# Tail of the expert phase: last two weighting steps shared between the vector and scalar engines, and last-half outputs summed and stored per token tile

A Trainium2 kernel in raw Bass, reviewed for correctness before it was run.

## The reference

~~~python
import numpy as np
import jax
import jax.numpy as jnp
def _softmax(x, axis=-1):
    return jax.nn.softmax(x, axis=axis)
def _gelu(x):
    return jax.nn.gelu(x, approximate=True)
def _silu(x):
    return jax.nn.silu(x)
def _sigmoid(x):
    return jax.nn.sigmoid(x)
def _layernorm(x, axis=-1, eps=1e-05):
    m = jnp.mean(x, axis=axis, keepdims=True)
    v = jnp.var(x, axis=axis, keepdims=True)
    return (x - m) / jnp.sqrt(v + eps)
def _scatter_add(tgt, idx, src, axis=0):
    return tgt.at[idx].add(src)
def _segment_sum(src, seg, n):
    return jax.ops.segment_sum(src, seg, n)
kernel_name = 'mk_flamingo_gated_d1_seqx_r8_fd175f'
def setup_inputs(seed: int=0):
    np.random.seed(seed)
    _w = jnp.asarray
    def _rec_inputs():
        import jax
        import jax.numpy as jnp
        _rk = jax.random.key(seed)
        x = 7.22e-05 + 1 * jax.random.normal(jax.random.fold_in(_rk, 1), (8, 128, 256), jnp.float32)
        _lenS = 128 - jax.random.randint(jax.random.fold_in(_rk, 7), (8,), 0, max(1, 128 // 4) + 1, jnp.int32)
        _lenS2 = 128 - jax.random.randint(jax.random.fold_in(_rk, 8), (8,), 0, max(1, 128 // 4) + 1, jnp.int32)
        _ctx_2048P = jax.random.normal(jax.random.fold_in(_rk, 11), (8, 16, 256), jnp.float32)
        _ctx_2048c = jax.random.dirichlet(jax.random.fold_in(_rk, 511), 0.3 * jnp.ones((16,), jnp.float32), (8, 128))
        _ctx_2048t = jnp.einsum('bsk,bkd->bsd', _ctx_2048c, _ctx_2048P)
        _ctx_2048t = _ctx_2048t * jax.lax.rsqrt(jnp.mean(jnp.square(_ctx_2048t)) + 1e-12) * 0.953939
        ctx_2048 = 4.13588e-05 + 0.999923 * (_ctx_2048t + 0.3 * jax.random.normal(jax.random.fold_in(_rk, 611), (8, 128, 256), jnp.float32))
        _validS = jnp.arange(128)[None, :] < _lenS[:, None]
        _validS2 = jnp.arange(128)[None, :] < _lenS2[:, None]
        _causal = jnp.tril(jnp.ones((128, 128), dtype=bool))
        mask_SxS2_bc0 = jnp.logical_not(jnp.broadcast_to(_validS2[0:1, :], (128, 128)))
        mask_BxS2_bk0 = jnp.logical_not(jnp.broadcast_to(_validS2[:, :], (8, 128)))
        _g = jax.random.normal(jax.random.fold_in(_rk, 9001), (2, 1), jnp.float32)
        _g = jnp.sign(_g) * jnp.maximum(jnp.abs(_g), 1.0) + (_g == 0) * 1.0
        g_xattn = _g[0]
        g_ffn = _g[1]
        return (x, ctx_2048, mask_SxS2_bc0, mask_BxS2_bk0, g_xattn, g_ffn)
    x, ctx_2048, mask_SxS2_bc0, mask_BxS2_bk0, g_xattn, g_ffn = _rec_inputs()
    def _L0_xattn_setup():
        import jax, jax.numpy as jnp
        import numpy as np
        B, LQ, LKV = (4, 128, 128)
        HID, H, G = (256, 32, 8)
        HD = HID // H
        HPG = H // G
        key = jax.random.key(seed)
        ks = jax.random.split(key, 10)
        s = 0.02
        inp = {'X': jax.random.normal(ks[0], (B, LQ, HID), jnp.float32), 'encoder_output': jax.random.normal(ks[1], (B, LKV, HID), jnp.float32), 'causal_mask': jnp.triu(jnp.ones((LQ, LKV), bool), 1), 'padding_mask': jnp.zeros((B, LKV), bool).at[B // 2:, LKV - LKV // 4:].set(True), 'Wq': jax.random.normal(ks[2], (HID, HID), jnp.float32) * s, 'bq': jnp.zeros((HID,), jnp.float32), 'Wk': jax.random.normal(ks[3], (G * HD, HID), jnp.float32) * s, 'bk': jnp.zeros((G * HD,), jnp.float32), 'Wv': jax.random.normal(ks[4], (G * HD, HID), jnp.float32) * s, 'bv': jnp.zeros((G * HD,), jnp.float32), 'Wo': jax.random.normal(ks[5], (HID, HID), jnp.float32) * s, 'bo': jnp.zeros((HID,), jnp.float32)}
        return inp
    _L0_xattn_all = _L0_xattn_setup()
    _L0_xattn_in = {k: v for k, v in _L0_xattn_all.items() if k in ('Wq', 'bq', 'Wk', 'bk', 'Wv', 'bv', 'Wo', 'bo')}
    del _L0_xattn_all
    def _L0_ffn_setup():
        import jax, jax.numpy as jnp
        import numpy as np
        B, T, D, F, E, K = (2, 128, 256, 96, 16, 2)
        key = jax.random.key(seed)
        k0, k1, k2, k3, k4 = jax.random.split(key, 5)
        scale = 0.02
        return {'x': jax.random.normal(k0, (B, T, D), dtype=jnp.float32), 'router_w': jax.random.normal(k1, (D, E), dtype=jnp.float32) * scale, 'gate_w': jax.random.normal(k2, (E, D, F), dtype=jnp.float32) * scale, 'up_w': jax.random.normal(k3, (E, D, F), dtype=jnp.float32) * scale, 'down_w': jax.random.normal(k4, (E, F, D), dtype=jnp.float32) * scale}
    _L0_ffn_all = _L0_ffn_setup()
    _L0_ffn_in = {k: v for k, v in _L0_ffn_all.items() if k in ('router_w', 'gate_w', 'up_w', 'down_w')}
    del _L0_ffn_all
    return {'x': x, 'ctx_2048': ctx_2048, 'mask_SxS2_bc0': mask_SxS2_bc0, 'mask_BxS2_bk0': mask_BxS2_bk0, 'g_xattn': g_xattn, 'g_ffn': g_ffn, 'L0_xattn_Wq': _L0_xattn_in['Wq'], 'L0_xattn_bq': _L0_xattn_in['bq'], 'L0_xattn_Wk': _L0_xattn_in['Wk'], 'L0_xattn_bk': _L0_xattn_in['bk'], 'L0_xattn_Wv': _L0_xattn_in['Wv'], 'L0_xattn_bv': _L0_xattn_in['bv'], 'L0_xattn_Wo': _L0_xattn_in['Wo'], 'L0_xattn_bo': _L0_xattn_in['bo'], 'L0_ffn_router_w': _L0_ffn_in['router_w'], 'L0_ffn_gate_w': _L0_ffn_in['gate_w'], 'L0_ffn_up_w': _L0_ffn_in['up_w'], 'L0_ffn_down_w': _L0_ffn_in['down_w']}
def reference(x, ctx_2048, mask_SxS2_bc0, mask_BxS2_bk0, g_xattn, g_ffn, L0_xattn_Wq, L0_xattn_bq, L0_xattn_Wk, L0_xattn_bk, L0_xattn_Wv, L0_xattn_bv, L0_xattn_Wo, L0_xattn_bo, L0_ffn_router_w, L0_ffn_gate_w, L0_ffn_up_w, L0_ffn_down_w):
    import jax
    import jax.numpy as jnp
    def _L0_xattn_ref(X, encoder_output, causal_mask, padding_mask, Wq, bq, Wk, bk, Wv, bv, Wo, bo):
        import jax, jax.numpy as jnp
        import numpy as np
        B, LQ, LKV = (4, 128, 128)
        HID, H, G = (256, 32, 8)
        HD = HID // H
        HPG = H // G
        b = X.shape[0]
        q = X @ Wq.T + bq
        k = encoder_output @ Wk.T + bk
        v = encoder_output @ Wv.T + bv
        q = q.reshape(b, LQ, G, HPG, HD).transpose(0, 2, 3, 1, 4)
        k = k.reshape(b, LKV, G, HD).transpose(0, 2, 1, 3)
        v = v.reshape(b, LKV, G, HD).transpose(0, 2, 1, 3)
        scores = jnp.einsum('bgrqd,bgkd->bgrqk', q, k) / jnp.sqrt(jnp.float32(HD))
        scores = jnp.where(causal_mask[None, None, None, :, :], -jnp.inf, scores)
        scores = jnp.where(padding_mask[:, None, None, None, :], -jnp.inf, scores)
        w = jax.nn.softmax(scores, axis=-1)
        out = jnp.einsum('bgrqk,bgkd->bgrqd', w, v)
        out = out.reshape(b, H, LQ, HD).transpose(0, 2, 1, 3).reshape(b, LQ, HID)
        return out @ Wo.T + bo
    def _L0_ffn_ref(x, router_w, gate_w, up_w, down_w):
        import jax, jax.numpy as jnp
        import numpy as np
        B, T, D, F, E, K = (2, 128, 256, 96, 16, 2)
        scores = jnp.einsum('btd,de->bte', x, router_w).astype(jnp.float32)
        probs = jax.nn.softmax(scores, axis=-1)
        routing_weights, routing_idx = jax.lax.top_k(probs, K)
        routing_weights = routing_weights / jnp.sum(routing_weights, axis=-1, keepdims=True)
        routing_weights = routing_weights.astype(x.dtype)
        one_hot = jax.nn.one_hot(routing_idx, E, dtype=x.dtype)
        combine = jnp.einsum('btk,btke->bte', routing_weights, one_hot)
        g = jnp.einsum('btd,edf->ebtf', x, gate_w)
        u = jnp.einsum('btd,edf->ebtf', x, up_w)
        h = jax.nn.silu(g) * u
        expert_out = jnp.einsum('ebtf,efd->ebtd', h, down_w)
        out = jnp.einsum('ebtd,bte->btd', expert_out, combine)
        return out
    x = x + jnp.tanh(g_xattn[0]) * _L0_xattn_ref(_layernorm(x, axis=-1), ctx_2048, mask_SxS2_bc0, mask_BxS2_bk0, L0_xattn_Wq, L0_xattn_bq, L0_xattn_Wk, L0_xattn_bk, L0_xattn_Wv, L0_xattn_bv, L0_xattn_Wo, L0_xattn_bo)
    x = x + jnp.tanh(g_ffn[0]) * _L0_ffn_ref(_layernorm(x, axis=-1), L0_ffn_router_w, L0_ffn_gate_w, L0_ffn_up_w, L0_ffn_down_w)
    return x
_drawn_inputs = setup_inputs
def setup_inputs(seed=0):
    import zlib
    import numpy as np
    out = dict(_drawn_inputs(seed))
    spreads = {'L0_xattn_bq': (0.0, 0.8),
     'L0_xattn_bk': (0.0, 0.8),
     'L0_xattn_bv': (0.0, 0.296),
     'L0_xattn_bo': (0.0, 0.1)}
    factors = {'L0_xattn_Wq': 8.0,
     'L0_xattn_Wk': 8.0,
     'L0_ffn_router_w': 8.0,
     'L0_ffn_gate_w': 8.0,
     'L0_ffn_up_w': 8.0,
     'L0_ffn_down_w': 8.0}
    for name, (base, spread) in spreads.items():
        noise = np.random.default_rng([zlib.crc32(name.encode()), seed]).standard_normal(out[name].shape)
        drawn = base * np.exp(spread * noise) if base else spread * noise
        out[name] = jnp.asarray(drawn.astype(out[name].dtype))
    for name, factor in factors.items():
        out[name] = (out[name] * factor).astype(out[name].dtype)
    return out
~~~

## The kernel before

This version passed the check below.

Parts that the change does not touch are left out, as marked.

~~~python
import numpy as np
from contextlib import ExitStack
import concourse.bass as bass
from concourse import mybir
P = 128
NB = 8
L = 128
NT = NB * L
D = 256
DC = D // P
HD = 8
G = 8
R = 4
GH = G // 2
QR = GH * HD
NQ = 2
TH = NT // NQ
TPH = NB // NQ
E = 16
F = 96
EPS = 1e-5
BIG = float(2 ** 100)
SCALE = 1.0 / float(np.sqrt(np.float32(HD)))
VW = 32
KR = 3 * QR + 2 * G
SQ_BANK = (0, 1, 5)
KZ = 3
LEAD = 12
RAMP = (8, 9, 11, 13, 15, 17, 19)
CH = NB * G
FT = E * F // P
UL = 3
WR = 4
CR = 3
GUC = 2 * DC * P
C_ID, C_G, C_IOTA, C_EPS, C_MH, C_E, C_N = 0, 128, 144, 160, 168, 176, 180
# ... lines 37 to 41 left out
ALU = mybir.AluOpType
ACT = mybir.ActivationFunctionType
X = mybir.AxisListType.X
# ... lines 45 to 62 left out
def build(nc, x, ctx_in, m_qk, m_pad, g_x, g_f, Wq, bq, Wk, bk, Wv, bv, Wo, bo, Rw, Gw, Uw, Dw, consts, pick, out):
    es = ExitStack()
    with es:
        def sb(name, shape, dt=F32):
            return es.enter_context(nc.sbuf_tensor(name, shape, dt))
        def sem(name):
            return es.enter_context(nc.semaphore(name))
        cst = sb("cst", [P, C_N])
        ident = cst[:, C_ID:C_ID + P]
        ident_b = sb("ident_b", [P, P], BF16)
        x_sb = sb("x_sb", [P, NB, D])
        xb_sb = sb("xb_sb", [P, NB, D])
        c_sb = sb("c_sb", [P, NB, D])
# ... lines 76 to 79 left out
        NQW, NKW = DC * D, DC * P
# ... lines 81 to 88 left out
        NBC = 2 * R + 5
# ... lines 90 to 114 left out
        pT = sb("pT", [P, 2, G // 2, R * L])
        o_sb = sb("o_sb", [P, R * L])
        rden = sb("rden", [P, R, G])
        an = sb("an", [P, G, R, HD])
        aT = [sb(f"aT{i}", [P, DC, L], F32R) for i in range(2)]
        s16 = vT
        sn = sb("sn", [P, NB, E])
        top = sb("top", [P, NB, 8])
        topi = sb("topi", [P, NB, 8], U32)
        topf = sb("topf", [P, NB, 8])
        dif = sb("dif", [P, NB])
        e2 = sb("e2", [P, NB])
        den2 = sb("den2", [P, NB])
        inv2 = sb("inv2", [P, NB])
        w1 = sb("w1", [P, NB])
        w2 = sb("w2", [P, NB])
        cb1 = sb("cb1", [P, NB, E])
        cb2 = sb("cb2", [P, NB, E])
        comb = sb("comb", [P, NB, E])
        p_flat = pT[:].rearrange("p h j n -> p (h j n)")
        q_flat = q4[:].rearrange("p h r n -> p (h r n)")
        act_g = p_flat[:, 0:2 * TH].rearrange("p (s n) -> p s n", s=2)
        h_su = p_flat[:, 2 * TH:(2 + UL) * TH].rearrange("p (s n) -> p s n", s=UL)
        h_all = p_flat[:, (2 + UL) * TH:(3 + UL) * TH]
        hh = q_flat[:, 0:2 * TH].rearrange("p (s n) -> p s n", s=2)
        hl = q_flat[:, 2 * TH:4 * TH].rearrange("p (s n) -> p s n", s=2)
        comb_t = sb("comb_t", [E, NT])
        c_rep = w_t[:, 0:CR * TH].bitcast(F32).rearrange("p (s n) -> p s n", s=CR)
        zero = sb("zero", [P, 1])
        def gu_view(t, flat):
            return t[:].rearrange(flat)[:, 0:WR * GUC].rearrange("p (s m c f) -> p s m c f", s=WR, m=2, c=DC)
        raw_gu = gu_view(c_sb, "p b d -> p (b d)")
        w_gu = [gu_view(t, "p c n -> p (c n)") for t in cT]
        raw_d = padf[:, 0:WR * D].rearrange("p (s n) -> p s n", s=WR)
        w_d = [sb(f"w_d{i}", [P, WR, D], F32R) for i in range(2)]
        comb_d = nc.dram_tensor("comb_d", (E, NT), F32).ap()
        bank = [es.enter_context(nc.psum_tensor(f"bank{i}", [P, 512], F32)) for i in range(8)]
        d_cst, d_wkv, d_wq, d_wo, d_ctx, d_x, d_b, d_bo, d_mask, d_gate, d_rw = (
            sem(n) for n in ("d_cst", "d_wkv", "d_wq", "d_wo", "d_ctx", "d_x", "d_b", "d_bo", "d_mask", "d_gate",
                             "d_rw"))
        d_x0 = sem("d_x0")
        d_raw = [sem(f"d_raw{i}") for i in range(WR)]
        d_out = sem("d_out")
        pool_init = sem("pool_init")
        pool_step = sem("pool_step")
        mask_ok = sem("mask_ok")
        xb_ok = sem("xb_ok")
        kz_ok = sem("kz_ok")
        d_rep = [sem(f"d_rep{i}") for i in range(CR)]
        rep_used = sem("rep_used")
        d_comb = [sem(f"d_comb{h}") for h in range(NQ)]
        var_ok = sem("var_ok")
        rstd_ok = sem("rstd_ok")
        xn_ok = sem("xn_ok")
        brow_ok = sem("brow_ok")
        d_qn = [sem(f"d_qn{r}") for r in range(R)]
        d_qc = [sem(f"d_qc{h}") for h in range(NQ)]
        d_kd = [sem(f"d_kd{h}") for h in range(NQ)]
        near_hi = sem("near_hi")
        far_hi = sem("far_hi")
# ... lines 175 to 178 left out
        job_lo = sem("job_lo")
        q_lo = sem("q_lo")
        k_ok = sem("k_ok")
        v_ok = sem("v_ok")
        mt_ok = sem("mt_ok")
        s_done = sem("s_done")
        max_ok = sem("max_ok")
        m_parts = sem("m_parts")
        st_done = sem("st_done")
        p_done = sem("p_done")
        pv_done = sem("pv_done")
        o_ok = sem("o_ok")
        masks_f = sem("masks_f")
        rw_ok = sem("rw_ok")
        vec = sem("vec")
        tg_ok = sem("tg_ok")
        dif_ok, e2_ok, comb_ok = sem("dif_ok"), sem("e2_ok"), sem("comb_ok")
        w_ok = sem("w_ok")
        wd_ok = sem("wd_ok")
        g_done = sem("g_done")
        u_done = sem("u_done")
        u_free = sem("u_free")
        a_ok = sem("a_ok")
        h_ok = sem("h_ok")
        y_done = sem("y_done")
        fin_ok = sem("fin_ok")
        PHASE_A = [("wkv",), ("c", 0, 0), ("c", 0, 1), ("wq",), ("x", 0, 0), ("x", 0, 1), ("bias",), ("kv", 0),
                   ("q", 0, 0), ("q", 0, 1), ("MT", 0)]
        AT_SLOT = {("vn", 0): 0, ("c", 1, 0): 0, ("c", 1, 1): 1, ("kv", 1): 3, ("x", 1, 0): 7, ("x", 1, 1): 8,
                   ("q", 1, 0): 9, ("q", 1, 1): 10, ("wo",): 12, ("vn", 1): 16}
        NORM_SLOT = {}
        for b in range(NB):
            if b:
                AT_SLOT["MT", b] = G * b - 3
            at = {0: (10, 13, 15, 18, 19), NB - 1: (9, 11, 13, 15, 16)}.get(b, (10, 12, 14, 18, 19))
            for j, k in zip((("TO", b), ("AT", b), ("WO", b), None, ("YT", b)), at):
                if j:
                    AT_SLOT[j] = G * b + k
                else:
                    NORM_SLOT[b] = G * b + k
        ROUTE = {"SC": (48, 73), "SN": (49, 75), "best": (52, 76), "weights": (55, 77), "CT": (58, 79)}
        for k in ("SC", "SN", "CT"):
            for h in range(NQ):
                AT_SLOT[k, h] = ROUTE[k][h]
        ORDER = [(t, h) for h in range(NQ) for t in range(WR)] + [(t, h) for t in range(WR, FT) for h in range(NQ)]
        LASTN = {t: max(n for n, (u, _) in enumerate(ORDER) if u == t) for t in range(FT)}
        GATE_SLOT = 57
        UP_SLOT = {0: 64, 1: 66, 2: 70, 3: 74, 4: 77, 5: 80, 6: 81}
        WEIGH_SLOT = {0: 66, 1: 70, 2: 74, 3: 77, 4: 83}
        DOWN_SLOT = {0: 68, 1: 72, 2: 76, 3: 78}
        SLOTS = 84
        LATER = sorted(AT_SLOT, key=lambda j: AT_SLOT[j])
        JOBS = PHASE_A + LATER
        NA = len(PHASE_A)
        jn = {j: n for n, j in enumerate(JOBS)}
        hn, count = {}, 0
        for j in JOBS:
            if j[0] in ("wkv", "wq", "wo", "c", "x", "AT", "YT") or j[0] in ("kv", "q") and j[1]:
                hn[j] = count
                count += {"kv": 2}.get(j[0], 1)
        ln = {j: n for n, j in enumerate(j for j in JOBS if j[0] not in ("MT", "q", "kv"))}
        def emptied(j):
            if j[0] == "MT":
                return mt_ok, j[1] + 1
            if j[0] == "q":
                return q_lo, DC * j[1] + j[2] + 1
            if j[0] == "kv":
                return k_ok, 2 * (j[1] + 1)
            return job_lo, ln[j] + 1
        A_BANK = (2, 3, 4, 5, 6, 7, 2, 4, 3, 6, 7, 7)
        BANK = {j: A_BANK[n] if n < NA else 6 + n % 2 for n, j in enumerate(JOBS)}
        def jbank(j):
            return bank[BANK[j]]
        def before(j):
            same = [k for k in JOBS[:jn[j]] if BANK[k] == BANK[j]]
            return same[-1] if same else None
        def issued(s):
            if s < 0:
                return G
            return RAMP[s] if s < len(RAMP) else min(CH, LEAD + s + 1)
        def ahead(s):
            return range(issued(s - 1), issued(s))
        def jobs_at(s):
            return [j for j in LATER if AT_SLOT.get(j) == s]
        def takes_at(s):
            return jobs_at(s - 1)
        def toks(t):
            return slice(t * L, (t + 1) * L)
        def half(h):
            return slice(h * TH, (h + 1) * TH)
        NEAR, FAR = slice(0, 2 * L), slice(2 * L, TH)
        def pieces(t):
            out_, at = [], P * t
            while at < P * (t + 1):
# ... lines 273 to 275 left out
                at += n
            return out_
        block = es.enter_context(nc.Block())
        @block.sync
        def _(sp):
            sp.dma_start(x_sb[:, 0:2, :], x[0:2].rearrange("b p d -> p b d")).then_inc(d_x0, 16)
            sp.dma_start(x_sb[:, 2:TPH, :], x[2:TPH].rearrange("b p d -> p b d")).then_inc(d_x, 16)
            sp.dma_start(c_sb[:, 0:TPH, :], ctx_in[0:TPH].rearrange("b p d -> p b d")).then_inc(d_ctx, 16)
            sp.dma_start(wq_n[:], Wq.rearrange("(o p) d -> p o d", p=P)).then_inc(d_wq, 16)
# ... lines 285 to 315 left out
            sp.wait_ge(d_x, 16)
            sp.dma_start(x_sb[:, TPH:NB, :], x[TPH:NB].rearrange("b p d -> p b d")).then_inc(d_x, 16)
            sp.wait_ge(d_ctx, 16)
            sp.dma_start(c_sb[:, TPH:NB, :], ctx_in[TPH:NB].rearrange("b p d -> p b d")).then_inc(d_ctx, 16)
# ... lines 320 to 333 left out
                    sp.wait_ge(wd_ok, t - WR + 1)
                s = t % WR
                for m, W in enumerate((Gw, Uw)):
                    for e, f0, f1, at in pieces(t):
                        sp.dma_start(raw_gu[:, s, m, :, at:at + f1 - f0],
                                     W[e, :, f0:f1].rearrange("(c p) f -> p c f", p=P)).then_inc(d_raw[s], 16)
                sp.dma_start(raw_d[:, s], Dw.rearrange("e f d -> (e f) d")[t * P:(t + 1) * P]).then_inc(d_raw[s], 16)
            def repeat_weights(n):
                t, h = ORDER[n]
                if t == 0:
                    sp.wait_ge(*emptied(("CT", h)))
                    sp.dma_start(comb_d[:, half(h)], comb_t[:, half(h)]).then_inc(d_comb[h], 16)
                    sp.wait_ge(d_comb[h], 16)
                if n >= CR:
                    sp.wait_ge(rep_used, n - CR + 1)
                for e, f0, f1, at in pieces(t):
                    sp.dma_start(c_rep[at:at + f1 - f0, n % CR],
                                 comb_d[e:e + 1, half(h)].to_broadcast([f1 - f0, TH])).then_inc(d_rep[n % CR], 16)
            for t in range(2 * WR):
                load_tile(t)
            for n in range(len(ORDER)):
                if 2 * WR <= n < FT:
                    load_tile(n)
                repeat_weights(n)
            for y in range(NB // 2):
                sp.wait_ge(fin_ok, y + 1)
                sp.dma_start(out[2 * y:2 * y + 2].rearrange("b p d -> p b d"), x_sb[:, 2 * y:2 * y + 2]).then_inc(d_out, 16)
            sp.wait_ge(d_out, 16 * (NB // 2))
        rep_count = []
        for n in range(len(ORDER)):
            rep_count.append(16 * len(pieces(ORDER[n][0])) + (rep_count[n - CR] if n >= CR else 0))
        raw_count = []
        for t in range(FT):
            raw_count.append(16 * (2 * len(pieces(t)) + 1) + (raw_count[t - WR] if t >= WR else 0))
        @block.gpsimd
        def _(pool):
            n_own = [0]
            def step(ins):
                n_own[0] += 1
                ins.then_inc(pool_step, 1)
                pool.wait_ge(pool_step, n_own[0])
            def inverse_deviation(k, t0, n):
                pool.wait_ge(var_ok, k + 1)
                step(pool.tensor_tensor(vare[:, t0:t0 + n], mv[:, t0:t0 + n, 1], cst[:, C_EPS:C_EPS + n], ALU.add))
                power = pool.tensor_tensor(rstd[:, t0:t0 + n], vare[:, t0:t0 + n], cst[:, C_MH:C_MH + n], ALU.pow)
                if k:
                    step(power)
                    step(pool.tensor_tensor(nmr[:, t0:t0 + n], mv[:, t0:t0 + n, 0], rstd[:, t0:t0 + n], ALU.mult))
                    pool.tensor_scalar(nmr[:, t0:t0 + n], nmr[:, t0:t0 + n], -1.0, None, ALU.mult).then_inc(rstd_ok, 1)
                else:
                    power.then_inc(rstd_ok, 1)
            pool.memset(k4[:].bitcast(F32), 1.0)
# ... lines 386 to 394 left out
            def separate_keys(b):
# ... lines 396 to 398 left out
                for hf in range(2):
# ... lines 400 to 404 left out
                    ins = pool.tensor_tensor(
                        kz[0:KR, s, g],
                        k4[0:KR, hf, toks(b)].bitcast(F32).unsqueeze(1).to_broadcast([KR, GH, L]),
                        cst[0:KR, C_G + GH * hf:C_G + GH * (hf + 1)].unsqueeze(2).to_broadcast([KR, GH, L]), ALU.mult)
                    ins.then_inc(kz_ok, 1)
            pool.wait_ge(masks_f, 2)
            pool.tensor_tensor(cmask[:, 0], padf[:, 0:L], mqk[:], ALU.add).then_inc(mask_ok, 1)
            separate_keys(0)
            step(pool.tensor_scalar(padf[:, L:NB * L], pad_u[:, L:NB * L], -BIG, None, ALU.mult))
            pool.tensor_tensor(cmask[:, 1:NB], padf[:, L:NB * L].rearrange("p (b k) -> p b k", b=NB - 1),
                               mqk[:].unsqueeze(1).to_broadcast([P, NB - 1, L]), ALU.add).then_inc(mask_ok, 1)
            separate_keys(1)
            separate_keys(2)
            pool.wait_ge(tg_ok, 1)
            pool.wait_ge(d_bo, 16)
            step(pool.tensor_tensor(bo_b[:], bo_b[:], tg[:, 0:1].to_broadcast([P, D]), ALU.mult))
            inverse_deviation(1, TPH, TPH)
            def add_bias(b):
                pool.tensor_tensor(xb_sb[:, b], x_sb[:, b], bo_b[:], ALU.add).then_inc(xb_ok, 1)
            add_bias(0)
            add_bias(1)
            def split_weights(t):
# ... lines 427 to 432 left out
                if t >= WR:
                    pool.wait_ge(u_done, LASTN[t - WR] + 1)
                step(pool.tensor_tensor(w_gu[0][:, s], gu, zero[:].unsqueeze(2).unsqueeze(3).to_broadcast([P, 2, DC, P]), ALU.add))
                pool.tensor_tensor(w_gu[1][:, s], gu, w_gu[0][:, s].bitcast(F32), ALU.subtract).then_inc(w_ok, 1)
                if t >= WR:
                    pool.wait_ge(y_done, 2 * (LASTN[t - WR] + 1))
                step(pool.tensor_tensor(w_d[0][:, s], raw_d[:, s], zero[:].to_broadcast([P, D]), ALU.add))
                pool.tensor_tensor(w_d[1][:, s], raw_d[:, s], w_d[0][:, s].bitcast(F32), ALU.subtract).then_inc(wd_ok, 1)
            def second_over_first(h):
                t4 = slice(h * TPH, (h + 1) * TPH)
# ... lines 443 to 459 left out
            second_over_first(1)
            pool.wait_ge(comb_ok, NQ)
            for t in range(WR, FT):
                split_weights(t)
        @block.scalar
        def _(sc):
            sc.dma_start(cst[:], consts).then_inc(d_cst, 16)
            sc.dma_start(wkv_n[0:64, :], Wk).then_inc(d_wkv, 16)
            sc.dma_start(wkv_n[64:128, :], Wv).then_inc(d_wkv, 16)
            def high(j):
                sc.wait_ge(job_done, jn[j] + 1)
                ps, k = jbank(j), j[0]
                if k == "wkv":
# ... lines 473 to 496 left out
                elif k == "AT":
                    if j[1]:
                        sc.wait_ge(job_done, jn["WO", j[1] - 1] + 1)
                    ins = nc.scalar.copy(aT[0][:], ps[:, 0:D].rearrange("p (c q) -> p c q", c=DC))
                elif k == "YT":
                    ins = nc.scalar.copy(xT[0][:, :, toks(j[1])], ps[:, 0:D].rearrange("p (c q) -> p c q", c=DC))
                ins.then_inc(job_hi, 1)
            def keys_high(at, done):
# ... lines 505 to 507 left out
            def queries_near_high(c):
                sc.wait_ge(job_done, jn["q", 0, c] + 1)
                for i in range(4):
                    hf, r, src = i % 2, 2 * c + i // 2, QR * i
# ... lines 512 to 516 left out
            for j in PHASE_A:
                if j == ("kv", 0):
                    sc.wait_ge(d_gate, 32)
                    nc.scalar.activation(tg[:], gate[:], ACT.Tanh).then_inc(tg_ok, 1)
                    sc.wait_ge(*emptied(("bias",)))
                    sc.wait_ge(pool_init, 1)
                    sc.wait_ge(job_done, jn[j] + 1)
                    keys_high(NEAR, near_hi)
                    for c in range(DC):
                        queries_near_high(c)
                    sc.wait_ge(k_near, 2)
                    keys_high(FAR, far_hi)
                    take_values(0)
                    for c in range(DC):
                        sc.wait_ge(q_near, 2 * (c + 1))
                        nc.scalar.activation(qc_hi[0][:, c, FAR], jbank(("q", 0, c))[:, FAR], ACT.Identity,
                                             bias=bias[:, 2 * R + 3 + c:2 * R + 4 + c]).then_inc(far_hi, 1)
# ... lines 534 to 536 left out
            def copy_o(b):
                sc.wait_ge(pv_done, 2 * b + 2)
                if b:
                    sc.wait_ge(job_done, jn["TO", b - 1] + 1)
                nc.scalar.copy(o_sb[:], bank[4][:]).then_inc(o_ok, 1)
            def normalise(k, t):
                sc.wait_ge(rstd_ok, k + 1)
                nc.scalar.activation(xn[:, t], x_sb[:, t], ACT.Identity, bias=nmr[:, t:t + 1], scale=rstd[:, t:t + 1]).then_inc(xn_ok, 1)
            def silu(n):
                sc.wait_ge(g_done, n + 1)
                if n >= 2:
                    sc.wait_ge(u_free, n - 1)
                nc.scalar.activation(act_g[:, n % 2], bank[0][:], ACT.Silu).then_inc(a_ok, 1)
            for s in range(SLOTS):
                for j in takes_at(s):
                    if j in hn or j[0] == "MT":
                        high(j)
                    if j == ("kv", 1):
                        take_values(1)
                if s < CH:
                    b, i = s // G, s % G
                    sc.wait_ge(st_done, s + 1)
                    if b and i % 4 == 0:
                        sc.wait_ge(pv_done, 2 * (b - 1) + i // 4 + 1)
                    nc.scalar.activation(pT[:, i // 4, i % 4, :], bank[2 + s % 2][:], ACT.Exp,
                                         scale=SCALE).then_inc(p_done, 1)
                if s % G == 1 and G < s < CH + G:
                    copy_o(s // G - 1)
                if s in (4, 5):
                    for t in (2 * s - 4, 2 * s - 3):
                        normalise(1, t)
                for b in range(NB):
                    if s == NORM_SLOT[b]:
                        if b == 0:
                            sc.wait_ge(d_qc[0], 16 * 3 * 4)
                        normalise(NQ + b, b)
                for n, at in UP_SLOT.items():
                    if s == at + 1:
                        silu(n)
            for n in range(len(UP_SLOT), len(ORDER)):
                silu(n)
        @block.vector
        def _(ve):
            n_own = [0]
            def own(ins):
                n_own[0] += 1
                return ins.then_inc(vec, 1)
            def settle():
                ve.wait_ge(vec, n_own[0])
            def statistics(t0, n):
                for t in range(t0, t0 + n):
                    own(nc.vector.bn_stats(stats[:, t], x_sb[:, t]))
                settle()
                for t in range(t0, t0 + n):
                    ins = nc.vector.bn_aggr(mv[:, t], stats[:, t])
                ins.then_inc(var_ok, 1)
            def normalise(k, t0, n):
                ve.wait_ge(rstd_ok, k + 1)
                for t in range(t0, t0 + n):
                    ins = nc.vector.tensor_scalar(xn[:, t], x_sb[:, t], mv[:, t, 0:1], rstd[:, t:t + 1],
                                                  ALU.subtract, ALU.mult)
                ins.then_inc(xn_ok, 1)
            def minus(dst, ps, hi):
                return nc.vector.tensor_tensor(dst, ps, hi.bitcast(F32), ALU.subtract)
            def minus_biased(dst, ps, col, hi):
                return nc.vector.scalar_tensor_tensor(dst, ps, col, hi.bitcast(F32), ALU.add, ALU.subtract)
            def keys_low(at, hi, n, done):
                for hf in range(2):
# ... lines 605 to 620 left out
            def take(j):
# ... lines 622 to 639 left out
                elif k == "kv":
                    s = half(j[1])
                    for hf in range(2):
                        ve.wait_ge(job_hi, hn[j] + hf + 1)
                        minus_biased(k4[2 * QR:3 * QR, hf, s], ps[QR * hf:QR * (hf + 1), :],
                                     bias[0:QR, 2 * R + hf:2 * R + hf + 1], k4[0:QR, hf, s]).then_inc(k_ok, 1)
                    return
                elif k == "vn":
                    ve.wait_ge(pool_init, 3)
# ... lines 649 to 706 left out
            ve.wait_ge(d_mask, 32)
            nc.vector.tensor_scalar(mqk[:], mqk_u[:], -BIG, None, ALU.mult).then_inc(masks_f, 1)
            nc.vector.tensor_scalar(padf[:, 0:L], pad_u[:, 0:L], -BIG, None, ALU.mult).then_inc(masks_f, 1)
            take(("bias",))
            ve.wait_ge(pool_init, 1)
# ... lines 712 to 720 left out
            def max_parts(b):
# ... lines 722 to 727 left out
                settle()
                nc.vector.tensor_tensor(mt[:, :, G:2 * G], mneg[:], mt[:, :, 0:G].bitcast(F32), ALU.subtract).then_inc(m_parts, 1)
            def best_two(h):
                ve.wait_ge(*emptied(("SN", h)))
# ... lines 732 to 735 left out
                settle()
                nc.vector.tensor_tensor(dif[:, t4], top[:, t4, 1], top[:, t4, 0], ALU.subtract).then_inc(dif_ok, 1)
                for t in tiles:
                    own(nc.vector.max_index(topi[:, t], top[:, t], sn[:, t]))
# ... lines 740 to 746 left out
            def expert_weights(h):
# ... lines 748 to 752 left out
                settle()
                own(nc.vector.tensor_scalar(w1[:, t4], inv2[:, t4], tg[:, 1:2], None, ALU.mult))
                own(nc.vector.scalar_tensor_tensor(w2[:, t4], inv2[:, t4], tg[:, 1:2], e2[:, t4], ALU.mult, ALU.mult))
                settle()
                for cb, w in ((cb1, w1), (cb2, w2)):
                    own(nc.vector.tensor_tensor(cb[:, t4], cb[:, t4], w[:, t4].unsqueeze(2).to_broadcast([P, TPH, E]),
                                                ALU.mult))
                settle()
                nc.vector.tensor_tensor(comb[:, t4], cb1[:, t4], cb2[:, t4], ALU.add).then_inc(comb_ok, 1)
            def gated(n):
                ve.wait_ge(a_ok, n + 1)
                ve.wait_ge(u_done, n + 1)
                if n == 0:
                    ve.wait_ge(pv_done, 2 * NB)
                if n >= UL:
                    ve.wait_ge(rep_used, n - UL + 1)
                nc.vector.tensor_tensor(h_su[:, n % UL], act_g[:, n % 2], bank[1][:], ALU.mult).then_inc(u_free, 1)
            def weigh(n):
                ve.wait_ge(u_free, n + 1)
                ve.wait_ge(d_rep[n % CR], rep_count[n])
                if n:
                    ve.wait_ge(h_ok, n)
                nc.vector.tensor_tensor(h_all, h_su[:, n % UL], c_rep[:, n % CR], ALU.mult).then_inc(rep_used, 1)
                ve.wait_ge(rep_used, n + 1)
                if n >= 2:
                    ve.wait_ge(y_done, 2 * (n - 1))
                own(nc.vector.tensor_copy(hh[:, n % 2], h_all))
                settle()
                nc.vector.tensor_tensor(hl[:, n % 2], h_all, hh[:, n % 2].bitcast(F32), ALU.subtract).then_inc(h_ok, 1)
            for n in range(G):
                row_max(n)
# ... lines 784 to 793 left out
            for s in range(SLOTS):
                if s < TPH:
                    own(nc.vector.bn_stats(stats[:, TPH + s], x_sb[:, TPH + s]))
                if s == TPH - 1:
                    settle()
# ... lines 799 to 801 left out
                if s == 20:
                    ve.wait_ge(pool_init, 4)
                    ve.wait_ge(d_rw, 16)
                    own(nc.vector.tensor_copy(rw[0][:, :, 0:E], rw_n[:]))
                    settle()
                    nc.vector.tensor_tensor(rw[1][:, :, 0:E], rw_n[:], rw[0][:, :, 0:E].bitcast(F32), ALU.subtract).then_inc(rw_ok, 1)
                for j in takes_at(s):
                    if j[0] != "MT":
                        take(j)
                for n, at in WEIGH_SLOT.items():
                    if s == at:
                        weigh(n)
                for n in ahead(s):
                    row_max(n)
                    if n % G == G - 1:
                        max_parts(n // G)
                for h in range(NQ):
                    if s == ROUTE["best"][h]:
                        best_two(h)
                    if s == ROUTE["weights"][h]:
                        expert_weights(h)
                for n, at in UP_SLOT.items():
                    if s == at + 1:
                        gated(n)
            for n in range(len(DOWN_SLOT), len(ORDER)):
                if n + 1 < len(ORDER):
                    weigh(n + 1)
                if n + UL < len(ORDER):
                    gated(n + UL)
            for y in range(NB // 2):
                ve.wait_ge(y_done, 2 * (len(ORDER) - NQ + y // 2) + y % 2 + 1)
                for t in (2 * y, 2 * y + 1):
                    ins = nc.vector.tensor_tensor(x_sb[:, t], bank[2 + y][:, t % 2 * D:(t % 2 + 1) * D], x_sb[:, t], ALU.add)
                ins.then_inc(fin_ok, 1)
        @block.tensor
        def _(pe):
            def mm(dst, a, b, start, stop):
                return nc.tensor.matmul(dst, a, b, start=start, stop=stop, skip_group_check=True)
            def three(dst, st, mv_, chunks, first=True):
                terms = [(st[0], mv_[0]), (st[0], mv_[1]), (st[1], mv_[0])]
                last = None
                for c in range(chunks):
                    for k, (a, b) in enumerate(terms):
                        last = mm(dst, a(c), b(c), first and c == 0 and k == 0, c == chunks - 1 and k == 2)
                return last
            def job(j):
                if before(j) is not None:
                    pe.wait_ge(*emptied(before(j)))
                    if before(j)[0] == "kv":
                        pe.wait_ge(v_ok, before(j)[1] + 1)
                ps, k = jbank(j), j[0]
                if k == "bias":
                    pe.wait_ge(brow_ok, 1)
                    pe.wait_ge(d_cst, 16)
                    ins = nc.tensor.transpose(ps[:, 0:NBC], bperm[:], ident[0:NBC, 0:NBC])
                elif k == "wkv":
                    pe.wait_ge(d_wkv, 32)
                    for c in range(DC):
# ... lines 860 to 892 left out
                elif k == "TO":
                    pe.wait_ge(o_ok, j[1] + 1)
                    for r in range(R):
                        ins = nc.tensor.transpose(ps[:, r * P:(r + 1) * P], o_sb[:, r * L:(r + 1) * L], ident)
                elif k == "AT":
                    pe.wait_ge(*emptied(("TO", j[1])))
# ... lines 899 to 925 left out
            def scores_q(n):
# ... lines 927 to 936 left out
                if n in (2 * G, TPH * G):
                    pe.wait_ge(d_qc[b // TPH], 16 * 3 * 4)
                s, g4, ps = b % KZ, slice(4 * hf, 4 * hf + 4), bank[SQ_BANK[n % 3]]
                mm(ps[:], q4[0:3 * QR, hf, r, toks(b)], kz[0:3 * QR, s, g4].rearrange("p g k -> p (g k)"), True, False)
                mm(ps[:], ident_b[:], cmask[:, b].unsqueeze(1).to_broadcast([P, 4, L]), False, True).then_inc(s_done, 1)
            def scores_k(n):
# ... lines 943 to 947 left out
                if g == 0:
                    pe.wait_ge(*emptied(("MT", b)))
                s, ps = b % KZ, bank[2 + n % 2][:].rearrange("p (r q) -> p r q", r=R)
                mm(ps, cmask[:, b], ident_b[:].unsqueeze(1).to_broadcast([P, R, L]), True, False)
                mm(ps, kz[0:KR, s, g], q4[0:KR, g // GH, :, toks(b)], False, True).then_inc(st_done, 1)
            def weigh_values(b, sub):
# ... lines 954 to 956 left out
                for j in range(4):
                    ins = mm(bank[4][VW * j:VW * (j + 1), :], vz[:, b, 2 * j + sub], pT[:, sub, j], sub == 0, sub == 1)
                ins.then_inc(pv_done, 1)
            def up(n, parts=(0, 1)):
                t, h = ORDER[n]
                s = t % WR
                pe.wait_ge(w_ok, t + 1)
                pe.wait_ge(*emptied(("YT", (h + 1) * TPH - 1)))
                if n == 0:
                    pe.wait_ge(max_ok, CH)
                for m in parts:
                    done, free = ((g_done, a_ok), (u_done, u_free))[m]
                    if n:
                        pe.wait_ge(free, n)
                    three(bank[m][:], [lambda c, i=i: w_gu[i][:, s, m, c] for i in range(2)],
                          [lambda c, i=i: xT[i][:, c, half(h)] for i in range(2)], DC).then_inc(done, 1)
            def down(n):
                t, h = ORDER[n]
                s = t % WR
                pe.wait_ge(wd_ok, t + 1)
                pe.wait_ge(h_ok, n + 1)
                if n == 0:
                    pe.wait_ge(p_done, CH)
                if h and ORDER[n - 1][1] == 0 and t == 0:
                    pe.wait_ge(o_ok, NB)
                for u in range(TPH):
                    ins = three(bank[2 + (h * TPH + u) // 2][:, u % 2 * D:(u % 2 + 1) * D],
                                [lambda c, i=i: (hh, hl)[i][:, n % 2, toks(u)] for i in range(2)],
                                [lambda c, i=i: w_d[i][:, s] for i in range(2)], 1, first=(t == 0 and u % 2 == 0))
                    if u % 2:
                        ins.then_inc(y_done, 1)
            def keep_busy(count):
                for _ in range(count):
                    mm(bank[2][:, 0:P], ident_b[:], ident_b[:], True, True)
            pe.wait_ge(mask_ok, 1)
            pe.wait_ge(pool_init, 3)
            pe.wait_ge(*emptied(("bias",)))
            keep_busy(24)
            for n in range(G):
                scores_q(n)
                keep_busy(3)
            keep_busy(18)
            job(("MT", 0))
            keep_busy(18)
            for s in range(SLOTS):
                if s < CH:
                    scores_k(s)
                for n in ahead(s):
                    scores_q(n)
                if s % G == 5 and s < CH:
                    weigh_values(s // G, 0)
                if s == UP_SLOT[0]:
                    up(0, (1,))
                if s % G == 0 and 0 < s <= CH:
# ... lines 1011 to 1018 left out
                for n, at in DOWN_SLOT.items():
                    if s == at:
                        down(n)
            for n in range(len(DOWN_SLOT), len(ORDER)):
                if n + UL < len(ORDER):
                    up(n + UL)
                down(n)
_INS = ['x', 'ctx_2048', 'mask_SxS2_bc0', 'mask_BxS2_bk0', 'g_xattn', 'g_ffn', 'L0_xattn_Wq', 'L0_xattn_bq',
        'L0_xattn_Wk', 'L0_xattn_bk', 'L0_xattn_Wv', 'L0_xattn_bv', 'L0_xattn_Wo', 'L0_xattn_bo',
        'L0_ffn_router_w', 'L0_ffn_gate_w', 'L0_ffn_up_w', 'L0_ffn_down_w']
def kernel(**inputs):
# ... lines 1030 to 1033 left out
    for name in _INS:
        a = np.ascontiguousarray(inputs[name])
        arrays[f"in_{name}"] = a
        args.append(nc.dram_tensor(f"in_{name}", a.shape, mybir.dt.from_np(a.dtype), kind="ExternalInput").ap())
    c = shape_constants()
    arrays["shape_constants"] = c
    args.append(nc.dram_tensor("shape_constants", c.shape, F32, kind="ExternalInput").ap())
    c = expert_rows()
    arrays["expert_rows"] = c
    args.append(nc.dram_tensor("expert_rows", c.shape, U8, kind="ExternalInput").ap())
    args.append(nc.dram_tensor("out_0", (NB, L, D), F32, kind="ExternalOutput").ap())
    build(nc, *args)
    r = _run(nc, [arrays], core_ids=[0])
    return r.results[0]["out_0"]
~~~

## The change

The change shortens the serial tail after the last expert tile. The last two weighted products go to separate buffers, `h_all` and the now idle `o_sb`, so both are computed back to back. The scalar engine makes their rounded high parts while the vector engine makes the low parts. The last `down` signals after each token tile through `tile_done`, so the final sums and output DMAs start per tile, and the stores are shared between the SP and ACT queues.

~~~diff
--- before.py
+++ after.py
@@ -137,8 +137,9 @@
         h_su = p_flat[:, 2 * TH:(2 + UL) * TH].rearrange("p (s n) -> p s n", s=UL)
         h_all = p_flat[:, (2 + UL) * TH:(3 + UL) * TH]
         hh = q_flat[:, 0:2 * TH].rearrange("p (s n) -> p s n", s=2)
         hl = q_flat[:, 2 * TH:4 * TH].rearrange("p (s n) -> p s n", s=2)
+        h_end = (h_all, o_sb[:])
         comb_t = sb("comb_t", [E, NT])
         c_rep = w_t[:, 0:CR * TH].bitcast(F32).rearrange("p (s n) -> p s n", s=CR)
         zero = sb("zero", [P, 1])
         def gu_view(t, flat):
@@ -199,8 +200,10 @@
         u_done = sem("u_done")
         u_free = sem("u_free")
         a_ok = sem("a_ok")
         h_ok = sem("h_ok")
+        end_high = sem("end_high")
+        tile_done = sem("tile_done")
         y_done = sem("y_done")
         fin_ok = sem("fin_ok")
         PHASE_A = [("wkv",), ("c", 0, 0), ("c", 0, 1), ("wq",), ("x", 0, 0), ("x", 0, 1), ("bias",), ("kv", 0),
                    ("q", 0, 0), ("q", 0, 1), ("MT", 0)]
@@ -226,8 +229,9 @@
         UP_SLOT = {0: 64, 1: 66, 2: 70, 3: 74, 4: 77, 5: 80, 6: 81}
         WEIGH_SLOT = {0: 66, 1: 70, 2: 74, 3: 77, 4: 83}
         DOWN_SLOT = {0: 68, 1: 72, 2: 76, 3: 78}
         SLOTS = 84
+        END = (len(ORDER) - 2, len(ORDER) - 1)
         LATER = sorted(AT_SLOT, key=lambda j: AT_SLOT[j])
         JOBS = PHASE_A + LATER
         NA = len(PHASE_A)
         jn = {j: n for n, j in enumerate(JOBS)}
@@ -354,12 +358,15 @@
             for n in range(len(ORDER)):
                 if 2 * WR <= n < FT:
                     load_tile(n)
                 repeat_weights(n)
-            for y in range(NB // 2):
+            for y in range(TPH // 2):
                 sp.wait_ge(fin_ok, y + 1)
                 sp.dma_start(out[2 * y:2 * y + 2].rearrange("b p d -> p b d"), x_sb[:, 2 * y:2 * y + 2]).then_inc(d_out, 16)
-            sp.wait_ge(d_out, 16 * (NB // 2))
+            for t in (TPH, TPH + 2):
+                sp.wait_ge(fin_ok, TPH // 2 + t - TPH + 1)
+                sp.dma_start(out[t], x_sb[:, t]).then_inc(d_out, 16)
+            sp.wait_ge(d_out, 16 * (TPH // 2 + TPH))
         rep_count = []
         for n in range(len(ORDER)):
             rep_count.append(16 * len(pieces(ORDER[n][0])) + (rep_count[n - CR] if n >= CR else 0))
         raw_count = []
@@ -574,8 +581,15 @@
                     if s == at + 1:
                         silu(n)
             for n in range(len(UP_SLOT), len(ORDER)):
                 silu(n)
+            for n in END:
+                sc.wait_ge(rep_used, n + 1)
+                sc.wait_ge(y_done, 2 * (n - 1))
+                nc.scalar.copy(hh[:, n % 2], h_end[n - END[0]]).then_inc(end_high, 1)
+            for t in (TPH + 1, TPH + 3):
+                sc.wait_ge(fin_ok, TPH // 2 + t - TPH + 1)
+                sc.dma_start(out[t], x_sb[:, t]).then_inc(d_out, 16)
         @block.vector
         def _(ve):
             n_own = [0]
             def own(ins):
@@ -823,17 +837,31 @@
                 for n, at in UP_SLOT.items():
                     if s == at + 1:
                         gated(n)
             for n in range(len(DOWN_SLOT), len(ORDER)):
-                if n + 1 < len(ORDER):
+                if n + 1 < END[0]:
                     weigh(n + 1)
                 if n + UL < len(ORDER):
                     gated(n + UL)
-            for y in range(NB // 2):
-                ve.wait_ge(y_done, 2 * (len(ORDER) - NQ + y // 2) + y % 2 + 1)
-                for t in (2 * y, 2 * y + 1):
-                    ins = nc.vector.tensor_tensor(x_sb[:, t], bank[2 + y][:, t % 2 * D:(t % 2 + 1) * D], x_sb[:, t], ALU.add)
-                ins.then_inc(fin_ok, 1)
+            for n in END:
+                ve.wait_ge(u_free, n + 1)
+                ve.wait_ge(d_rep[n % CR], rep_count[n])
+                if n == END[0]:
+                    ve.wait_ge(h_ok, n)
+                nc.vector.tensor_tensor(h_end[n - END[0]], h_su[:, n % UL], c_rep[:, n % CR], ALU.mult).then_inc(rep_used, 1)
+            for n in END:
+                ve.wait_ge(rep_used, n + 1)
+                ve.wait_ge(end_high, n - END[0] + 1)
+                nc.vector.tensor_tensor(hl[:, n % 2], h_end[n - END[0]], hh[:, n % 2].bitcast(F32), ALU.subtract).then_inc(h_ok, 1)
+            def final_sum(t):
+                return nc.vector.tensor_tensor(x_sb[:, t], bank[2 + t // 2][:, t % 2 * D:(t % 2 + 1) * D], x_sb[:, t], ALU.add)
+            for y in range(TPH // 2):
+                ve.wait_ge(y_done, 2 * END[0] + y + 1)
+                final_sum(2 * y)
+                final_sum(2 * y + 1).then_inc(fin_ok, 1)
+            for t in range(TPH, NB):
+                ve.wait_ge(tile_done, t - TPH + 1)
+                final_sum(t).then_inc(fin_ok, 1)
         @block.tensor
         def _(pe):
             def mm(dst, a, b, start, stop):
                 return nc.tensor.matmul(dst, a, b, start=start, stop=stop, skip_group_check=True)
@@ -982,9 +1010,11 @@
                 for u in range(TPH):
                     ins = three(bank[2 + (h * TPH + u) // 2][:, u % 2 * D:(u % 2 + 1) * D],
                                 [lambda c, i=i: (hh, hl)[i][:, n % 2, toks(u)] for i in range(2)],
                                 [lambda c, i=i: w_d[i][:, s] for i in range(2)], 1, first=(t == 0 and u % 2 == 0))
-                    if u % 2:
+                    if n == END[1]:
+                        ins.then_inc(tile_done, 1)
+                    elif u % 2:
                         ins.then_inc(y_done, 1)
             def keep_busy(count):
                 for _ in range(count):
                     mm(bank[2][:, 0:P], ident_b[:], ident_b[:], True, True)
~~~

## The check

The check is the build for the chip, then a run in the instruction-level simulator with its race detector on. The run must end, and the outputs must be finite and agree with the reference within bounds. The ways it can end:

A. it passes
B. a data race: two accesses to the same memory (SBUF, PSUM or DRAM) that nothing orders, a PSUM bank conflict among them
C. a semaphore race: a wait that different increments can meet, or an increment or clear that is not ordered with a wait and can change what the wait sees
D. deadlock or hang: instructions wait on each other for ever, whether the build finds the cycle, the simulator stops, or the run times out
E. NaN or inf turns up in an output or on the way
F. wrong values: finite, but they differ from the reference by more than the check allows
G. a read of memory that was never written or still holds another tile's data, or an access out of bounds
H. the build refuses the kernel: no space, an operand or instruction that the hardware rules do not allow, or a check of the builder such as low-precision accumulation
I. the chip stops the program with an error

## The review, before the run

With `FT = 12`, `ORDER` has 24 entries and `END = (22, 23)`, which are `(11, 0)` and `(11, 1)`.

**Weighting counts.** The vector loop now runs `weigh` up to 21 and `gated` up to 23. Product 22 waits `u_free >= 23`, its `d_rep`, and `h_ok >= 22`, so the last reads of `h_all` are finished. The products raise `rep_used` to 23 and 24, and the scalar engine waits for exactly those values. Safe.

**`o_sb` reuse.** It is F32 `[P, 512]`, which matches `TH`. Its last writer is `copy_o(7)` and its last reader is the PE transpose in `("TO", 7)`. The vector engine drains that job (TO is not in `hn`) long before product 23. Safe, although the body of `take` is partly hidden.

**`hh` and `hl` reuse.** The scalar engine waits `y_done >= 2 * (n - 1)`, which is 42 and 44. Those values mean `down(20)` and `down(21)` have finished, the last readers of slots 0 and 1. The vector engine writes `hl` after `end_high`, so it inherits that order. `down(22)` and `down(23)` wait `h_ok` 23 and 24, which follow both halves. A scalar copy into an F32R tile is already used for `aT[0]`.

**Progress.** `up(23)` is issued before `down(20)`, and `gated(23)` precedes the tail on the vector engine. `silu(23)` precedes the tail on the scalar engine. No cycle was found.

**Remaining counts.** `y_done` stops at 46, and the first two sum pairs wait 45 and 46. `fin_ok` reaches 6: SP waits 1, 2, 3, 5 and ACT waits 4, 6. Six DMAs raise `d_out` by 96, which equals `16 * (2 + 4)`. The single wait takes the full total, so using two queues is harmless.

**PSUM banks in the final sums, the least trusted place.** In `down(23)`, `h = 1`, so tiles u = 0..3 go to `bank[2 + (4 + u) // 2]`, that is banks 4, 4, 5, 5. Even u uses columns 0:256 and odd u uses 256:512, always on all 128 partitions.

The old code signalled only at `if u % 2`, after both tiles of a bank were complete. Now `ins.then_inc(tile_done, 1)` fires after every u. The vector engine waits `tile_done >= 1` and runs `final_sum(4)`, reading `bank[4][:, 0:256]`. PE goes straight on to u = 1 and writes `bank[4][:, 256:512]`. Nothing makes PE wait for that read, and the read does not wait for `tile_done >= 2`. The same holds for `final_sum(6)` against u = 3 in bank 5.

The bytes are disjoint, but the bank and quadrants are the same. The Trainium skill's page "PSUM — Partial Sum Buffer" says a PE write and a vector read of one bank and quadrant at once is a collision, even at disjoint columns, and must be guarded by bank and quadrant.

Older code follows this rule. The scalar engine waits `k_near` and `q_near` before reading FAR columns of a bank whose NEAR columns the vector engine reads. No byte hazard visible in the code shown explains those waits.

Timing gives no shelter. A tile is three matmuls, perhaps 0.5 µs, and a 256-column vector sum from PSUM takes about 0.4 µs. `final_sum(2)` and `final_sum(3)` occupy about 0.8 µs after `down(22)` ends, while u = 1 could run from roughly 0.5 to 1.0 µs. An overlap in bank 4 is likely, and one in bank 5 more so, because by then the vector engine is waiting on each tile.

**Numerics and layout.** The arithmetic is unchanged, accumulation flags are unchanged, and per-tile output slices match `out[t]`. No new SBUF is allocated, only two semaphores.

Chances: A 14%, B 78%, C 2%, D 2%, E 0.5%, F 1%, G 0.5%, H 1.5%, I 0.5%.

Forecast: B

## The result

The version failed with a data race.

~~~text
PsumBankConflict: PSUM bank conflict (core 0): DVE READ(bank4) and the earlier PE WRITE(bank4) both use PSUM bank 4, partitions 0-31, and nothing orders them: the earlier instruction is PE instruction #1209 and engine DVE is only synchronized with PE instructions through #1206. Two engines may not access one 2048-byte PSUM bank within the same 32-partition quadrant at the same time, reads included and whether or not their bytes overlap (here partitions 0-127 on PE and 0-127 on DVE): the bank is one single-ported RAM per partition and the hardware does not arbitrate. On trn2 the NEFF runs to completion and NRT reports TRAINIUM_NC_ERROR_TYPE_PSUM_COLLISION (NRT_EXEC_COMPLETED_WITH_ERR, code 1004), a colliding read can return corrupted data and a colliding Activation or DVE write is mostly dropped; measured for every pairing of a PE write, an Activation read or write and a DVE read or write in one block, clean across quadrants and across banks. Order the two with a semaphore wait, or put them on different banks. (neuron-cc's scheduler fences such pairs, in a pass concourse does not run; Tile serializes the accesses to each PSUM bank.)
Prior Instruction I-3480 :  PE Matmult out=[dt.float32@bank4_set+256:[[512, 128], [1, 256]]] in=[dt.float32r@w_d0_set+768:[[1024, 128], [1, 256]], dt.float32r@q4_set+1664:[[8192, 128], [1, 128]]] start_tensor_calc=False stop_tensor_calc=True tile_size=(128, 128) tile_position=(0, 0)  update:S[tile_done]++1
Current Instruction I-1799 : DVE TensorTensor wait:S[tile_done]>=1 out=[dt.float32@x_sb_set+1024:[[2048, 128], [1, 256]]] in=[dt.float32@bank4_set:[[512, 128], [1, 256]], dt.float32@x_sb_set+1024:[[2048, 128], [1, 256]]] op=AluOpType.add  update:S[fin_ok]++1
~~~

## The repair

A later version passed the same check. Against the failing version:

~~~diff
--- before.py
+++ after.py
@@ -196,19 +196,18 @@
         dif_ok, e2_ok, comb_ok = sem("dif_ok"), sem("e2_ok"), sem("comb_ok")
         w_ok = sem("w_ok")
         wd_ok = sem("wd_ok")
         g_done = sem("g_done")
         u_done = sem("u_done")
         u_free = sem("u_free")
         a_ok = sem("a_ok")
         h_ok = sem("h_ok")
         end_high = sem("end_high")
-        tile_done = sem("tile_done")
         y_done = sem("y_done")
         fin_ok = sem("fin_ok")
         PHASE_A = [("wkv",), ("c", 0, 0), ("c", 0, 1), ("wq",), ("x", 0, 0), ("x", 0, 1), ("bias",), ("kv", 0),
                    ("q", 0, 0), ("q", 0, 1), ("MT", 0)]
         AT_SLOT = {("vn", 0): 0, ("c", 1, 0): 0, ("c", 1, 1): 1, ("kv", 1): 3, ("x", 1, 0): 7, ("x", 1, 1): 8,
                    ("q", 1, 0): 9, ("q", 1, 1): 10, ("wo",): 12, ("vn", 1): 16}
         NORM_SLOT = {}
         for b in range(NB):
             if b:
@@ -853,19 +852,19 @@
                 ve.wait_ge(end_high, n - END[0] + 1)
                 nc.vector.tensor_tensor(hl[:, n % 2], h_end[n - END[0]], hh[:, n % 2].bitcast(F32), ALU.subtract).then_inc(h_ok, 1)
             def final_sum(t):
                 return nc.vector.tensor_tensor(x_sb[:, t], bank[2 + t // 2][:, t % 2 * D:(t % 2 + 1) * D], x_sb[:, t], ALU.add)
             for y in range(TPH // 2):
                 ve.wait_ge(y_done, 2 * END[0] + y + 1)
                 final_sum(2 * y)
                 final_sum(2 * y + 1).then_inc(fin_ok, 1)
             for t in range(TPH, NB):
-                ve.wait_ge(tile_done, t - TPH + 1)
+                ve.wait_ge(y_done, 2 * END[1] + (t - TPH) // 2 + 1)
                 final_sum(t).then_inc(fin_ok, 1)
         @block.tensor
         def _(pe):
             def mm(dst, a, b, start, stop):
                 return nc.tensor.matmul(dst, a, b, start=start, stop=stop, skip_group_check=True)
             def three(dst, st, mv_, chunks, first=True):
                 terms = [(st[0], mv_[0]), (st[0], mv_[1]), (st[1], mv_[0])]
                 last = None
                 for c in range(chunks):
@@ -1005,21 +1004,19 @@
                 pe.wait_ge(h_ok, n + 1)
                 if n == 0:
                     pe.wait_ge(p_done, CH)
                 if h and ORDER[n - 1][1] == 0 and t == 0:
                     pe.wait_ge(o_ok, NB)
                 for u in range(TPH):
                     ins = three(bank[2 + (h * TPH + u) // 2][:, u % 2 * D:(u % 2 + 1) * D],
                                 [lambda c, i=i: (hh, hl)[i][:, n % 2, toks(u)] for i in range(2)],
                                 [lambda c, i=i: w_d[i][:, s] for i in range(2)], 1, first=(t == 0 and u % 2 == 0))
-                    if n == END[1]:
-                        ins.then_inc(tile_done, 1)
-                    elif u % 2:
+                    if u % 2:
                         ins.then_inc(y_done, 1)
             def keep_busy(count):
                 for _ in range(count):
                     mm(bank[2][:, 0:P], ident_b[:], ident_b[:], True, True)
             pe.wait_ge(mask_ok, 1)
             pe.wait_ge(pool_init, 3)
             pe.wait_ge(*emptied(("bias",)))
             keep_busy(24)
             for n in range(G):
~~~

## Which parts matter

Each of these was run through the same check:

- only the part of the repair at lines 862 to 862 (from `ve.wait_ge(tile_done, t - TPH + 1)`) of the failing version: deadlocked ("DeadlockException: Deadlock detected! / simulate(): machine quiescent with 9 timeline(s) still parked — deadlock: /   core 0 I-1799: parked on SemWait { wait: SyncWait { sync_type: semaphore, id: 174, ant_name: Some("y_done"), wait_mode: sem_ge_imm, wait_value: Some(47), wait_reg: None }, receive_overhead_ns: 7 }")
- only the part of the repair at lines 1014 to 1016 (from `if n == END[1]:`) of the failing version: deadlocked ("DeadlockException: Deadlock detected! / simulate(): machine quiescent with 9 timeline(s) still parked — deadlock: /   core 0 I-1799: parked on SemWait { wait: SyncWait { sync_type: semaphore, id: 173, ant_name: Some("tile_done"), wait_mode: sem_ge_imm, wait_value: Some(1), wait_reg: None }, receive_overhead_ns: 7 }")
- the repair without its part at lines 205 to 205 (from `tile_done = sem("tile_done")`) of the failing version: passed the check

## Why

**The fault.** It lies between two places in the change. In `down`, for the last trip, PE signals after every token tile:

`if n == END[1]:`
`    ins.then_inc(tile_done, 1)`

On the vector engine, each final sum of the last half starts on its own tile's count:

`ve.wait_ge(tile_done, t - TPH + 1)`
`final_sum(t).then_inc(fin_ok, 1)`

`ORDER` has 24 entries, so `END[1]` is 23, which is `(11, 1)`. With `h = 1` and `TPH = 4`, the output bank `2 + (h * TPH + u) // 2` is 4, 4, 5, 5 for u = 0..3. Tiles u = 0 and u = 1 are therefore the two column halves of bank 4, each over all 128 partitions.

**The message, decoded.**
- The DVE instruction waits `S[tile_done]>=1` and writes `x_sb_set+1024`. At 256 elements per tile, that is t = 4, so it is `final_sum(4)`, reading columns 0:256 of bank 4.
- The PE matmul writes `bank4_set+256` and has `stop_tensor_calc=True`.
- It reads `q4_set+1664`. `hl` starts at 1024, slot `n % 2 = 1` adds 512 and `toks(1)` adds 128, which gives 1664.
- It reads `w_d0_set+768`, slot 3, and 11 % 4 = 3.
- So it is the third matmul of u = 1 in `down(23)`.

Each tile is three matmuls. If PE instructions are numbered consecutively here, #1207 to #1209 belong to u = 1. Then #1206 is the last matmul of u = 0, the one that carries the first `tile_done` increment. That agrees with "only synchronized with PE instructions through #1206". A count of 1 covers u = 0 and nothing of u = 1, and PE waits for nothing before it writes u = 1. The bytes are disjoint, but the bank and partitions are the same.

`final_sum(6)`, with `tile_done >= 3`, has the same relation to u = 3 in bank 5. The run printed only the bank 4 pair, so bank 5 rests on reading.

**The repair.** Two parts act together.
- In `down`, `if u % 2:` again raises `y_done` only after the second tile of a bank, in the last trip too. `y_done` now ends at 48 instead of 46.
- On the vector engine, `ve.wait_ge(y_done, 2 * END[1] + (t - TPH) // 2 + 1)` waits for 47 at t = 4 and 5, and for 48 at t = 6 and 7.

Count 47 is raised by PE's last write to bank 4, and 48 by its last write to bank 5. After 47, PE writes only bank 5. The reads of a bank therefore follow every write to it. This cures the fault and does more than silence the checker.

**The parts, as run.**
- With only the new wait, PE's last trip still raises `tile_done`, so `y_done` stops at 46. The vector loop over `range(TPH, NB)` comes after all earlier vector work, and PE has nothing left after `down(23)` that raises `y_done`. The run parks on `y_done` with `wait_value: Some(47)`.
- With only the restored increment, the vector engine reaches the same loop and waits for `tile_done` at 1, which no line raises any more. The run parks there.
- Without the removal of `tile_done = sem("tile_done")`, the check passes. That line is only tidying.

Each half alone deadlocked, so neither works without the other. The rest of the change stays in the passing version: `h_end`, `end_high`, the per-tile `fin_ok`, and the stores split between SP and ACT. It has no part in the fault.

**Not settled.** The evidence does not say whether the two accesses overlap in time, or how much of the shorter tail the repair gives up.

## On a chip

It can do harm on a chip: the Trainium skill's page "PSUM — Partial Sum Buffer" reports that a TensorE write and a VectorE read of one bank and quadrant at once raise `PSUM_COLLISION` (status 1004) and mostly give the reader wrong data, even at disjoint columns. Whether `final_sum(4)` and the u = 1 matmuls meet in time on hardware is not shown; nothing in the code keeps them apart.

## The review in hindsight

The review was right in cause and letter. The deciding step was to compute the banks of `down(23)` as "banks 4, 4, 5, 5" and then set the new per-tile signal against the old `if u % 2`. It named the exact pair the tool reported: `final_sum(4)` against PE's u = 1 write at columns 256:512.

Two supports were weaker than they read. The paragraph beginning "Timing gives no shelter" rests on estimated durations. The message needs none of them, because it objects that "nothing orders them". The guess that bank 5 is the likelier overlap was not borne out or refuted, since only bank 4 was printed.

The appeal to `k_near` and `q_near` as proof of a house rule says the vector engine reads the NEAR columns. The lines that raise those semaphores and the body of `keys_low` are left out, so that is inference. The argument stands without it, on the quoted increment, the quoted wait and the skill page's rule.

## What to carry to other kernels

When a change makes a producer's signal finer, from once per PSUM bank to once per tile, compute which tiles share a bank. If a later write of the producer lands in the bank and quadrants that the consumer has just been released to read, and does not wait for that read, the two can collide, even when the columns are disjoint. Here the cure was to release the reader on the last write to the bank. Move the increment and the wait together: here each half of the repair alone deadlocked.
